# A change to a kernel

A Trainium2 kernel in Tile. Each change is traced through the code before it is run; then its result is given, and at the end why.

## The inputs

From the reference program:

~~~python
kernel_name = 'mk_xattn_ffn_d1_seqx_r2_6088c4'
~~~

The reference program's inputs, by name, type and shape:

~~~text
x: float32 [2, 2048, 512]
ctx_1024: float32 [2, 128, 512]
mask_Bx1xSxS2_fk0: float32 [2, 1, 2048, 128]
L0_xattn_wq_w: float32 [512, 512]
L0_xattn_wq_b: float32 [512]
L0_xattn_wk_w: float32 [512, 512]
L0_xattn_wk_b: float32 [512]
L0_xattn_wv_w: float32 [512, 512]
L0_xattn_wv_b: float32 [512]
L0_xattn_wo_w: float32 [512, 512]
L0_xattn_wo_b: float32 [512]
L0_ffn_w_freq_real: float32 [512, 512]
L0_ffn_w_freq_imag: float32 [512, 512]
L0_ffn_bias: float32 [512]
~~~

## The kernel

This version passes the check below.

~~~python
import math
from contextlib import ExitStack
import concourse.bass as bass
import concourse.tile as tile
from concourse import mybir
from concourse.masks import make_identity
from concourse._compat import with_exitstack
FP = mybir.dt.float32
AF = mybir.ActivationFunctionType
ALU = mybir.AluOpType
AX = mybir.AxisListType
P = 128
LN_EPS = 1e-5
MASKED = -1e9
UNIT = -MASKED
@with_exitstack
def kernel_body(
    ctx: ExitStack,
    tc: tile.TileContext,
    x: bass.AP,
    enc: bass.AP,
    mask: bass.AP,
    wq_w: bass.AP,
    wq_b: bass.AP,
    wk_w: bass.AP,
    wk_b: bass.AP,
    wv_w: bass.AP,
    wv_b: bass.AP,
    wo_w: bass.AP,
    wo_b: bass.AP,
    wf_re: bass.AP,
    wf_im: bass.AP,
    ffn_b: bass.AP,
    dft_cos: bass.AP,
    dft_sin: bass.AP,
    out: bass.AP,
):
    nc = tc.nc
    B, S, D = x.shape
    K = enc.shape[1]
    DH = 32
    H = D // DH
    NC = D // P
    NR = P // DH
    HH = H // 2
    TG = 4
    GQ = TG * P
    assert K == P and S % GQ == 0 and NC == 4 and NR == 4
    SCALE = 1.0 / math.sqrt(DH)
    const = ctx.enter_context(tc.tile_pool(name="const", bufs=1))
    big = ctx.enter_context(tc.tile_pool(name="big", bufs=1))
    work = ctx.enter_context(tc.tile_pool(name="work", bufs=2))
    small = ctx.enter_context(tc.tile_pool(name="small", bufs=4))
    ps_sc = ctx.enter_context(
        tc.tile_pool(name="ps_sc", bufs=2, space=bass.MemoryType.PSUM)
    )
    ps_tp = ctx.enter_context(
        tc.tile_pool(name="ps_tp", bufs=2, space=bass.MemoryType.PSUM)
    )
    ps_mm = ctx.enter_context(
        tc.tile_pool(name="ps_mm", bufs=2, space=bass.MemoryType.PSUM)
    )
    HD = D // 2
    HC = NC // 2
    def big_tile(tag, bufs, name):
        return big.tile([P, NC, D], FP, tag=tag, bufs=bufs, name=name)
    def chunks(rows):
        return rows.rearrange("(c p) n -> p c n", p=P)
    def const_tile(shape, name):
        return const.tile(shape, FP, tag=name, name=name)
    ident = const_tile([P, P], "ident")
    make_identity(nc, ident)
    ctx.enter_context(tc.manual_schedule())
    flip = const_tile([P, P], "flip")
    nc.vector.tensor_copy(flip, ident[:, P - 1 :: -1])
    power = const_tile([P, TG], "power")
    nc.vector.memset(power, -0.5)
    ngroups = B * S // GQ
    last = ngroups - 1
    def place(i):
        return divmod(i * GQ, S)
    rows, groups, masks = {}, {}, {}
    def load_rows(i):
        b, q0 = place(i)
        rows[i] = []
        for t in range(TG):
            xt = work.tile([P, D], FP, tag="rows", bufs=TG, name=f"rows_{i}_{t}")
            nc.sync.dma_start(xt, x[b, q0 + t * P : q0 + (t + 1) * P, :])
            rows[i].append(xt)
    def load_residual(i):
        b, q0 = place(i)
        xs = groups[i] = big_tile("x", 2, f"x_{i}")
        for t in range(TG):
            nc.sync.dma_start(xs[:, t, :], x[b, q0 + t * P : q0 + (t + 1) * P, :])
    def load_mask(i):
        b, q0 = place(i)
        mt = masks[i] = work.tile([P, TG, K], FP, tag="mask", name=f"mask_{i}")
        nc.sync.dma_start(
            mt, mask[b, 0, q0 : q0 + GQ, :].rearrange("(t p) k -> p t k", p=P)
        )
    bk = const_tile([P, NC], "bk")
    bq = const_tile([P, NC], "bq")
    wk = big_tile("qT", 2, "wk")
    wv = big_tile("qT", 2, "wv")
    wq = const_tile([P, NC, D], "wq")
    nc.scalar.dma_start(wk[:, :HC, :], chunks(wk_w[:HD, :]))
    enc_sb = []
    for b in range(B):
        e = work.tile([P, D], FP, tag="norm", bufs=3, name=f"enc_{b}")
        nc.sync.dma_start(e, enc[b])
        enc_sb.append(e)
    nc.sync.dma_start(wk[:, HC:, :], chunks(wk_w[HD:, :]))
    nc.scalar.dma_start(bk, wk_b.rearrange("(c p) -> p c", p=P))
    nc.scalar.dma_start(bq, wq_b.rearrange("(c p) -> p c", p=P))
    nc.scalar.dma_start(wq, chunks(wq_w))
    load_rows(0)
    load_mask(0)
    load_rows(1)
    nc.sync.dma_start(wv, chunks(wv_w))
    bv = const_tile([P, D], "bv")
    nc.sync.dma_start(bv, wv_b.partition_broadcast(P))
    wr = big_tile("x", 2, "wr")
    wi = big_tile("x", 2, "wi")
    row0 = const_tile([1, 2, D], "row0")
    nc.sync.dma_start(row0[:, 0, :], wf_re[0:1, :])
    nc.sync.dma_start(row0[:, 1, :], wf_im[0:1, :])
    nc.sync.dma_start(wr[:, :HC, :], chunks(wf_re[1 : HD + 1, :]))
    nc.sync.dma_start(wr[:, HC:, :], chunks(wf_re[HD:, :]))
    nc.sync.dma_start(wi[:, :HC, :], chunks(wf_im[1 : HD + 1, :]))
    nc.sync.dma_start(wi[:, HC:, :], chunks(wf_im[HD:, :]))
    dft = big_tile("pt", 6, "dft")
    nc.sync.dma_start(dft[:, :HC, :], chunks(dft_cos[HD:, :]))
    nc.sync.dma_start(dft[:, HC:, :], chunks(dft_sin[HD:, :]))
    wo = const_tile([P, NC, D], "wo")
    nc.sync.dma_start(wo, chunks(wo_w))
    bo = const_tile([P, D], "bo")
    nc.sync.dma_start(bo, wo_b.partition_broadcast(P))
    bf = const_tile([P, D], "bf")
    nc.sync.dma_start(bf, ffn_b.partition_broadcast(P))
    def transpose_rows(dst, src, name, eng):
        ps = ps_tp.tile([P, NC, P], FP, tag="tp", name=f"tp_{name}")
        for c in range(NC):
            nc.tensor.transpose(ps[:, c, :], src[:, c * P : (c + 1) * P], ident)
        if eng is nc.scalar:
            nc.scalar.copy(dst, ps)
        else:
            eng.tensor_copy(dst, ps)
    def chain(name, lhs, rhs, width=D):
        ps = ps_mm.tile([P, D], FP, tag="mm", name=name)
        for c in range(NC):
            nc.tensor.matmul(
                ps[:, :width], lhs(c), rhs(c), start=(c == 0), stop=(c == NC - 1)
            )
        return ps[:, :width]
    def statistics(xt, mv, name):
        st = small.tile([P, 6], FP, tag="st", name=f"st_{name}")
        nc.vector.bn_stats(st, xt)
        nc.vector.bn_aggr(mv, st)
    def inverse_deviations(rstd, var):
        nc.gpsimd.tensor_scalar(rstd, var, LN_EPS, None, ALU.add)
        nc.gpsimd.tensor_tensor(rstd, rstd, power[:, : rstd.shape[1]], ALU.pow)
    def normalize(dst, src, mv, rstd):
        nc.vector.tensor_scalar(
            dst, src, mv[:, 0:1], rstd, ALU.subtract, ALU.mult
        )
    rels, stats, xnTs, qTs = {}, {}, {}, {}
    def relative(i, t, eng):
        xt = rows[i][t]
        d = work.tile([P, D], FP, tag="rel", bufs=4, name=f"rel_{i}_{t}")
        eng.tensor_scalar(d, xt, xt[:, 0:1], None, ALU.subtract)
        rels.setdefault(i, []).append(d)
    def query_statistics(i, first, end):
        if first == 0:
            mv = small.tile([P, TG, 2], FP, tag="mv", name=f"mv_{i}")
            rstd = small.tile([P, TG], FP, tag="rstd", name=f"rstd_{i}")
            stats[i] = mv, rstd
        mv, rstd = stats[i]
        for t in range(first, end):
            statistics(rels[i][t], mv[:, t, :], f"a{i}_{t}")
        if i == 0:
            inverse_deviations(rstd[:, first:end], mv[:, first:end, 1])
        elif end == TG:
            inverse_deviations(rstd, mv[:, :, 1])
    def query_norm(i, t):
        mv, rstd = stats[i]
        normalize(rels[i][t], rels[i][t], mv[:, t, :], rstd[:, t : t + 1])
    def query_transposes(i, t):
        if t == 0:
            xnTs[i] = big_tile("xnT", 1, f"xnT_{i}")
        transpose_rows(
            xnTs[i][:, :, t * P : (t + 1) * P], rels[i][t], f"a{i}_{t}", nc.scalar
        )
    class Queries:
        def __init__(self, i, g):
            self.i, self.g = i, g
        def pe(self):
            i, g = self.i, self.g
            if g == 0:
                qTs[i] = big_tile("qT", 2, f"qT_{i}")
            self.ps = chain(
                f"q_{i}_{g}",
                lambda c: wq[:, c, g * P : (g + 1) * P],
                lambda c: xnTs[i][:, c, :],
            )
        def evict(self):
            nc.scalar.activation(
                qTs[self.i][:, self.g, :],
                self.ps,
                AF.Identity,
                bias=bq[:, self.g : self.g + 1],
            )
        on_vector = False
    weights = {}
    def scores(i, t):
        b = place(i)[0]
        sc = [
            ps_sc.tile([P, 2, NC, K], FP, tag="sc", name=f"sc_{i}_{t}_{hf}")
            for hf in range(2)
        ]
        for g in range(NC):
            for r in range(NR):
                rows = slice(r * DH, (r + 1) * DH)
                nc.tensor.matmul(
                    sc[r // 2][:, r % 2, g, :],
                    qTs[i][rows, g, t * P : (t + 1) * P],
                    kT[rows, g, b * K : (b + 1) * K],
                    start=True,
                    stop=True,
                )
        return sc
    class Softmax:
        def __init__(self, i, t, hf, sc):
            self.n = f"{i}_{t}_{hf}"
            self.sc = sc
            self.mrow = masks[i][:, t, :].unsqueeze(1).to_broadcast([P, HH, K])
        def masked(self):
            self.w = work.tile([P, HH, K], FP, tag="w", bufs=5, name=f"w_{self.n}")
            nc.vector.tensor_tensor(
                self.w, self.sc.rearrange("p r g k -> p (r g) k"), self.mrow, ALU.mult
            )
        def maxima(self):
            w = self.w
            nc.vector.scalar_tensor_tensor(w, w, 0.0, w, ALU.is_equal, ALU.subtract)
            self.nmax = small.tile([P, HH], FP, tag="nmax", name=f"nmax_{self.n}")
            nc.vector.tensor_reduce(self.nmax, w, AX.X, ALU.min)
            nc.vector.tensor_scalar(self.nmax, self.nmax, UNIT, None, ALU.mult)
        def exponentials(self):
            w = self.w
            self.den = small.tile([P, HH], FP, tag="den", name=f"den_{self.n}")
            for h in range(HH):
                nc.scalar.activation(
                    w[:, h, :],
                    w[:, h, :],
                    AF.Exp,
                    bias=self.nmax[:, h : h + 1],
                    scale=-UNIT,
                    accum_out=self.den[:, h : h + 1],
                )
        def divided(self):
            w = self.w
            rden = small.tile([P, HH], FP, tag="rden", name=f"rden_{self.n}")
            nc.vector.reciprocal(rden, self.den)
            nc.gpsimd.tensor_tensor(
                w, w, rden.unsqueeze(2).to_broadcast([P, HH, K]), ALU.mult
            )
    pts = {}
    def transposed_weights(i, t, first, end):
        if t == 0 and first == 0:
            pts[i] = [big_tile("pt", 6, f"pt_{i}_{g}") for g in range(NC)]
        ws = weights[i, t]
        for g in range(first, end):
            ps = ps_tp.tile([P, NR, P], FP, tag="tp", name=f"tpw_{i}_{t}_{g}")
            for r in range(NR):
                nc.tensor.transpose(
                    ps[:, r, :], ws[r // 2].w[:, (r % 2) * NC + g, :], ident
                )
            nc.scalar.copy(pts[i][g][:, :, t * P : (t + 1) * P], ps)
    cTs = {}
    def context(i, first, end):
        b = place(i)[0]
        if first == 0:
            cTs[i] = big_tile("cT", 1, f"cT_{i}")
        cT = cTs[i]
        for g in range(first, end):
            ps = ps_mm.tile([P, GQ], FP, tag="mm", name=f"c_{i}_{g}")
            for r in range(NR):
                h = g * NR + r
                nc.tensor.matmul(
                    ps[r * DH : (r + 1) * DH, :],
                    v[:, b, h * DH : (h + 1) * DH],
                    pts[i][g][:, r, :],
                    start=True,
                    stop=True,
                )
            nc.scalar.copy(cT[:, g, :], ps)
    def output_bias(i):
        xs = groups[i]
        for t in range(TG):
            nc.gpsimd.tensor_tensor(xs[:, t, :], xs[:, t, :], bo, ALU.add)
    fstats = {}
    class Project:
        def __init__(self, i, t):
            self.i, self.t = i, t
        def pe(self):
            i, t = self.i, self.t
            self.ps = chain(
                f"o_{i}_{t}",
                lambda c: cTs[i][:, c, t * P : (t + 1) * P],
                lambda c: wo[:, c, :],
            )
        def evict(self):
            xt = groups[self.i][:, self.t, :]
            nc.vector.tensor_tensor(xt, self.ps, xt, ALU.add)
        on_vector = True
    def ffn_statistics(i, t):
        n = f"f{i}_{t}"
        mv = small.tile([P, 2], FP, tag="mvf", name=f"mv_{n}")
        rstd = small.tile([P, 1], FP, tag="rstdf", name=f"rstd_{n}")
        statistics(groups[i][:, t, :], mv, n)
        inverse_deviations(rstd, mv[:, 1:2])
        fstats[i, t] = mv, rstd
    norms, nTs = {}, {}
    def ffn_norm(i, t):
        xt = groups[i][:, t, :]
        mv, rstd = fstats.pop((i, t))
        n = work.tile([P, D], FP, tag="norm", bufs=3, name=f"norm_f{i}_{t}")
        normalize(n, xt, mv, rstd)
        nc.gpsimd.tensor_tensor(xt, xt, bf, ALU.add)
        norms[i, t] = n
    def ffn_transposes(i, t):
        nTs[i, t] = work.tile([P, NC, P], FP, tag="nT", name=f"nT_{i}_{t}")
        transpose_rows(nTs[i, t], norms.pop((i, t)), f"f{i}_{t}", nc.scalar)
    class Ffn:
        def __init__(self, i, t):
            self.i, self.t = i, t
        def pe(self):
            nT = nTs.pop((self.i, self.t))
            self.ps = chain(
                f"y_{self.i}_{self.t}",
                lambda c: nT[:, c, :],
                lambda c: m_ffn[:, c, :],
            )
        def evict(self):
            b, q0 = place(self.i)
            xt = groups[self.i][:, self.t, :]
            nc.vector.tensor_tensor(xt, self.ps, xt, ALU.add)
            nc.sync.dma_start(
                out[b, q0 + self.t * P : q0 + (self.t + 1) * P, :], xt
            )
        on_vector = True
    encT = work.tile([P, NC, B * K], FP, tag="w", bufs=5, name="encT")
    kT = const_tile([P, NC, B * K], "kT")
    v = const_tile([P, B, D], "v")
    def keys():
        nc.scalar.mul(bk, bk, SCALE / UNIT)
        for b in range(B):
            transpose_rows(
                encT[:, :, b * K : (b + 1) * K], enc_sb[b], f"enc_{b}", nc.vector
            )
        for g in range(NC):
            ps = chain(
                f"k_{g}",
                lambda c: wk[:, c, g * P : (g + 1) * P],
                lambda c: encT[:, c, :],
                B * K,
            )
            nc.scalar.activation(
                kT[:, g, :], ps, AF.Identity, bias=bk[:, g : g + 1], scale=SCALE / UNIT
            )
    class Values:
        def __init__(self, b):
            self.b = b
        def pe(self):
            self.ps = chain(
                f"v_{self.b}",
                lambda c: encT[:, c, self.b * K : (self.b + 1) * K],
                lambda c: wv[:, c, :],
            )
        def evict(self):
            nc.vector.tensor_tensor(v[:, self.b, :], self.ps, bv, ALU.add)
        on_vector = True
    m_ffn = const_tile([P, NC, D], "m_ffn")
    half = big_tile("pt", 6, "half")
    cols = big.tile([P, 4, HC, HD], FP, tag="cT", bufs=1, name="cols")
    class FoldRows:
        def __init__(self, name, t, other, sign, c):
            self.name, self.t, self.other, self.sign = name, t, other, sign
            self.c = c
        def pe(self):
            t, c = self.t, self.c
            self.low = ps_mm.tile([P, D], FP, tag="mm", name=f"low_{self.name}_{c}")
            nc.tensor.matmul(
                self.low, flip, t[:, HC - 1 - c, :], start=True, stop=True
            )
        def evict(self):
            t, c = self.t, self.c
            total, high = t[:, HC - 1 - c, :], t[:, HC + c, :]
            nc.vector.tensor_tensor(total, self.low, high, ALU.add)
            if c == 0:
                nc.vector.tensor_copy(total[0:1, :], high[0:1, :])
            nc.vector.tensor_tensor(high, high, self.low, ALU.subtract)
            if c == 0:
                nc.vector.tensor_scalar(
                    high[0:1, :], row0[:, self.other, :], self.sign, None, ALU.mult
                )
        on_vector = True
    def fold_columns():
        up, down = slice(HD + 1, D), slice(HD - 1, 0, -1)
        rp, rm, ip, im = wr[:, :HC, :], wr[:, HC:, :], wi[:, :HC, :], wi[:, HC:, :]
        for k, (x1, x2, op, first) in enumerate(
            (
                (rp[:, :, up], rp[:, :, down], ALU.add, rp[:, :, HD : HD + 1]),
                (im[:, :, up], im[:, :, down], ALU.add, im[:, :, HD : HD + 1]),
                (ip[:, :, down], ip[:, :, up], ALU.subtract, rp[:, :, 0:1]),
                (rm[:, :, up], rm[:, :, down], ALU.subtract, im[:, :, 0:1]),
            )
        ):
            nc.vector.tensor_tensor(cols[:, k, :, 1:], x1, x2, op)
            nc.vector.tensor_copy(cols[:, k, :, 0:1], first)
    class Half:
        def __init__(self, what, g):
            self.what, self.g = what, g
        def pe(self):
            what, g = self.what, self.g
            self.ps = chain(
                f"half_{what}_{g}",
                lambda i: cols[
                    :,
                    2 * what + i // HC,
                    HC - 1 - i if i < HC else i - HC,
                    g * P : (g + 1) * P,
                ],
                lambda i: dft[:, i, :],
            )
        def evict(self):
            nc.scalar.copy(half[:, self.what * HC + self.g, :], self.ps)
        on_vector = False
    class FfnMatrix:
        def __init__(self, g):
            self.g = g
        def pe(self):
            g = self.g
            self.ps = chain(
                f"m_{g}",
                lambda i: half[:, i, g * P : (g + 1) * P],
                lambda i: dft[:, i, :],
            )
        def evict(self):
            nc.scalar.mul(m_ffn[:, self.g, :], self.ps, 1.0 / D)
        on_vector = False
    carried = []
    def run(job):
        job.pe()
        job.evict()
    def call(work):
        for f, *args in work:
            f(*args)
    def slot(i, t, chains, turned=None, early=(), pool=(), on_a=(), on_b=(), on_c=(), end=()):
        first, second, third = chains
        sc = scores(i, t)
        halves = weights[i, t] = [Softmax(i, t, hf, sc[hf]) for hf in range(2)]
        halves[0].masked()
        while carried:
            carried.pop(0).evict()
        call(pool)
        call(early)
        halves[0].maxima()
        def start(job):
            if job:
                job.pe()
                if not job.on_vector:
                    job.evict()
        def finish(job):
            if job and job.on_vector:
                job.evict()
        start(first)
        if turned:
            transposed_weights(*turned, 0, NC // 2)
        halves[0].exponentials()
        halves[1].masked()
        finish(first)
        call(on_a)
        halves[1].maxima()
        start(second)
        if turned:
            transposed_weights(*turned, NC // 2, NC)
        halves[1].exponentials()
        halves[0].divided()
        finish(second)
        call(on_b)
        if third:
            third.pe()
            if end:
                third.evict()
            else:
                carried.append(third)
        call(end)
        halves[1].divided()
        call(on_c)
    keys()
    for t in range(TG):
        relative(0, t, nc.vector)
        query_statistics(0, t, t + 1)
        if t > 0:
            query_norm(0, t - 1)
    query_norm(0, TG - 1)
    for t in range(TG):
        query_transposes(0, t)
        relative(1, t, nc.gpsimd)
    query_statistics(1, 0, TG)
    for t in range(TG):
        query_norm(1, t)
    folds = [
        FoldRows(name, w, other, sign, c)
        for name, w, other, sign in (("wr", wr, 1, -1.0), ("wi", wi, 0, 1.0))
        for c in range(HC)
    ]
    for g in range(NC):
        run(Queries(0, g))
        if g > 0:
            run(folds[g - 1])
    halves_of = [Half(what, g) for what in range(2) for g in range(HC)]
    m = [FfnMatrix(g) for g in range(NC)]
    none = [None] * TG
    for i in range(ngroups):
        p, pp, n, nn = i - 1, i - 2, i + 1, i + 2
        has_n, has_nn = n <= last, nn <= last
        q = [Queries(n, g) for g in range(NC)] if has_n else none
        q_nn = Queries(nn, 0) if has_nn else None
        o = [Project(p, t) for t in range(TG)] if p >= 0 else none
        f_pp = [Ffn(pp, t) for t in range(TG)] if pp >= 0 else none
        f_p = Ffn(p, 0) if p >= 0 else None
        if i == 0:
            first, second = [Values(0), Values(1), q[0]], [q[1], q[2], q[3]]
            third, fourth = halves_of[:3], [halves_of[3], m[0], q_nn]
        else:
            if i == 1:
                first, second = [m[1], m[2], q[1]], [q[2], q[3], m[3]]
            else:
                first, second = [f_pp[1], f_pp[2], q[1]], [q[2], q[3], f_pp[3]]
            third, fourth = o[:3], [o[3], f_p, q_nn]
            if not has_n:
                first, second = [f_pp[1], f_pp[2], None], [f_pp[3], o[0], None]
                third, fourth = [o[1], o[2], None], [o[3], f_p, None]
        def ahead(*work):
            return list(work) if has_nn else []
        def behind(*work):
            return list(work) if p >= 0 else []
        def before(*work):
            return list(work) if pp >= 0 else []
        call(ahead((load_rows, nn)))
        if has_n:
            load_mask(n)
        call(before((load_residual, p)))
        slot(
            i,
            0,
            first,
            turned=(p, TG - 1) if p >= 0 else None,
            early=(
                [(query_transposes, n, t) for t in range(TG)]
                if i == 0
                else before((ffn_transposes, pp, 1), (ffn_transposes, pp, 2))
            ),
            pool=ahead(*[(relative, nn, t, nc.gpsimd) for t in range(TG)]),
            on_b=before((ffn_norm, pp, 3)) + ahead((query_statistics, nn, 0, 2)),
            on_c=ahead((query_statistics, nn, 2, TG)),
            end=(
                [(run, folds[3])] if i == 0 else [(context, p, 0, 2 if has_n else NC)]
            ),
        )
        slot(
            i,
            1,
            second,
            turned=(i, 0),
            early=(behind((context, p, 2, NC)) if has_n else [])
            + before((ffn_transposes, pp, 3)),
            pool=behind((output_bias, p)) if p > 0 else [],
            on_b=([(fold_columns,)] if i == 0 else [])
            + ahead((query_norm, nn, 0), (query_norm, nn, 1)),
        )
        if i == 0:
            load_residual(0)
            nc.vector.memset(dft[0:1, HC, :], 1.0)
        slot(
            i,
            2,
            third,
            turned=(i, 1),
            early=ahead((query_transposes, nn, 0), (query_transposes, nn, 1)),
            pool=behind((output_bias, p)) if p == 0 else [],
            on_b=behind((ffn_statistics, p, 0))
            + ahead((query_norm, nn, 2), (query_norm, nn, 3))
            + behind((ffn_norm, p, 0)),
            on_c=behind((ffn_statistics, p, 1)),
        )
        if i == last:
            load_residual(last)
        slot(
            i,
            3,
            fourth,
            turned=(i, 2),
            early=ahead((query_transposes, nn, 2), (query_transposes, nn, 3))
            + behind((ffn_transposes, p, 0)),
            on_a=behind((ffn_statistics, p, 2)),
            on_b=behind((ffn_statistics, p, 3), (ffn_norm, p, 1)),
            on_c=behind((ffn_norm, p, 2)),
        )
    while carried:
        carried.pop(0).evict()
    p = last - 1
    f = [Ffn(p, t) for t in range(TG)]
    ffn_transposes(p, 1)
    ffn_transposes(p, 2)
    run(f[1])
    ffn_norm(p, 3)
    run(f[2])
    ffn_transposes(p, 3)
    output_bias(last)
    run(f[3])
    transposed_weights(last, TG - 1, 0, NC)
    context(last, 0, NC)
    o = [Project(last, t) for t in range(TG)]
    f = [Ffn(last, t) for t in range(TG)]
    for t in range(TG):
        run(o[t])
        ffn_statistics(last, t)
        ffn_norm(last, t)
        if t >= 2:
            ffn_transposes(last, t - 2)
    for t in range(TG):
        run(f[t])
        if t + 2 < TG:
            ffn_transposes(last, t + 2)
_INS = [
    "x",
    "ctx_1024",
    "mask_Bx1xSxS2_fk0",
    "L0_xattn_wq_w",
    "L0_xattn_wq_b",
    "L0_xattn_wk_w",
    "L0_xattn_wk_b",
    "L0_xattn_wv_w",
    "L0_xattn_wv_b",
    "L0_xattn_wo_w",
    "L0_xattn_wo_b",
    "L0_ffn_w_freq_real",
    "L0_ffn_w_freq_imag",
    "L0_ffn_bias",
]
def kernel(**inputs):
    import numpy as np
    import concourse.bacc as bacc
    from concourse.bass_utils import run_bass_kernel_spmd
    arrays = {f"in_{n}_dram": np.ascontiguousarray(inputs[n]) for n in _INS}
    d = arrays["in_x_dram"].shape[-1]
    turn = np.arange(d)
    angle = 2.0 * np.pi * (np.outer(turn, turn) % d) / d
    arrays["dft_cos_dram"] = np.cos(angle).astype(np.float32)
    arrays["dft_sin_dram"] = np.sin(angle).astype(np.float32)
    nc = bacc.Bacc("TRN2", target_bir_lowering=False, num_devices=1)
    args = [
        nc.dram_tensor(n, a.shape, mybir.dt.from_np(a.dtype), kind="ExternalInput").ap()
        for n, a in arrays.items()
    ]
    shape = arrays["in_x_dram"].shape
    args.append(nc.dram_tensor("out_0_dram", shape, FP, kind="ExternalOutput").ap())
    with tile.TileContext(nc) as tc:
        kernel_body(tc, *args)
    r = run_bass_kernel_spmd(nc, [arrays], core_ids=[0])
    return r.results[0]["out_0_dram"]
~~~

## The check

Each version is built for the chip and then run in the instruction-level simulator with its race detector on. The run must end, and the outputs must be finite and agree with the reference within bounds. A version can fail by a data race, a semaphore race, a deadlock, NaN or inf, wrong values, a read of memory that it has not written, or a refusal by the build. The simulator fills memory that was never written with NaN and refuses most reads of bytes that still belong to an earlier tile. Tile gives a tile its slot at its first write; tiles of one tag take their slots in the order in which the code first writes them, while other ready work may be reordered; a deadlock over slots is found when the kernel is built.

## Change 1, to the kernel above

~~~diff
--- before.py
+++ after.py
@@ -343,7 +343,9 @@
         def evict(self):
             b, q0 = place(self.i)
             xt = groups[self.i][:, self.t, :]
-            nc.vector.tensor_tensor(xt, self.ps, xt, ALU.add)
+            nc.vector.scalar_tensor_tensor(
+                xt, self.ps, 1.0 / D, xt, ALU.mult, ALU.add
+            )
             nc.sync.dma_start(
                 out[b, q0 + self.t * P : q0 + (self.t + 1) * P, :], xt
             )
@@ -415,39 +417,49 @@
                 (rm[:, :, up], rm[:, :, down], ALU.subtract, im[:, :, 0:1]),
             )
         ):
-            nc.vector.tensor_tensor(cols[:, k, :, 1:], x1, x2, op)
-            nc.vector.tensor_copy(cols[:, k, :, 0:1], first)
-    class Half:
-        def __init__(self, what, g):
-            self.what, self.g = what, g
+            nc.gpsimd.tensor_tensor(cols[:, k, :, 1:], x1, x2, op)
+            nc.gpsimd.tensor_copy(cols[:, k, :, 0:1], first)
+    class Mirrored:
+        def __init__(self, name, lhs, dst):
+            self.name, self.lhs, self.dst = name, lhs, dst
         def pe(self):
-            what, g = self.what, self.g
-            self.ps = chain(
-                f"half_{what}_{g}",
-                lambda i: cols[
-                    :,
-                    2 * what + i // HC,
-                    HC - 1 - i if i < HC else i - HC,
-                    g * P : (g + 1) * P,
-                ],
-                lambda i: dft[:, i, :],
+            ps = ps_mm.tile([P, D], FP, tag="mm", name=self.name)
+            even, self.odd = ps[:, : HD + 1], ps[:, HD + 1 :]
+            for i in range(NC):
+                nc.tensor.matmul(
+                    even if i < HC else self.odd,
+                    self.lhs(i),
+                    dft[:, i, : HD + 1] if i < HC else dft[:, i, 1:HD],
+                    start=(i % HC == 0),
+                    stop=(i % HC == HC - 1),
+                )
+            one = ps_tp.tile([P, 1], FP, tag="tp", name=f"one_{self.name}")
+            nc.tensor.matmul(one, self.lhs(HC), ident[:, 0:1], start=True, stop=True)
+            add = small.tile([P, 1], FP, tag="add", name=f"add_{self.name}")
+            nc.scalar.copy(add, one)
+            nc.scalar.activation(
+                self.dst[:, : HD + 1], even, AF.Identity, bias=add
             )
         def evict(self):
-            nc.scalar.copy(half[:, self.what * HC + self.g, :], self.ps)
-        on_vector = False
-    class FfnMatrix:
-        def __init__(self, g):
-            self.g = g
-        def pe(self):
-            g = self.g
-            self.ps = chain(
-                f"m_{g}",
-                lambda i: half[:, i, g * P : (g + 1) * P],
-                lambda i: dft[:, i, :],
-            )
-        def evict(self):
-            nc.scalar.mul(m_ffn[:, self.g, :], self.ps, 1.0 / D)
-        on_vector = False
+            low, high = self.dst[:, 1:HD], self.dst[:, D - 1 : HD : -1]
+            nc.vector.tensor_tensor(high, low, self.odd, ALU.subtract)
+            nc.vector.tensor_tensor(low, low, self.odd, ALU.add)
+        on_vector = True
+    def half_of(what, g):
+        return Mirrored(
+            f"half_{what}_{g}",
+            lambda i: cols[
+                :,
+                2 * what + i // HC,
+                HC - 1 - i if i < HC else i - HC,
+                g * P : (g + 1) * P,
+            ],
+            half[:, what * HC + g, :],
+        )
+    def m_of(g):
+        return Mirrored(
+            f"m_{g}", lambda i: half[:, i, g * P : (g + 1) * P], m_ffn[:, g, :]
+        )
     carried = []
     def run(job):
         job.pe()
@@ -517,10 +529,9 @@
     ]
     for g in range(NC):
         run(Queries(0, g))
-        if g > 0:
-            run(folds[g - 1])
-    halves_of = [Half(what, g) for what in range(2) for g in range(HC)]
-    m = [FfnMatrix(g) for g in range(NC)]
+        run(folds[g])
+    h = [half_of(what, g) for what in range(2) for g in range(HC)]
+    m = [m_of(g) for g in range(NC)]
     none = [None] * TG
     for i in range(ngroups):
         p, pp, n, nn = i - 1, i - 2, i + 1, i + 2
@@ -531,11 +542,11 @@
         f_pp = [Ffn(pp, t) for t in range(TG)] if pp >= 0 else none
         f_p = Ffn(p, 0) if p >= 0 else None
         if i == 0:
-            first, second = [Values(0), Values(1), q[0]], [q[1], q[2], q[3]]
-            third, fourth = halves_of[:3], [halves_of[3], m[0], q_nn]
+            first, second = [q[0], Values(0), Values(1)], [q[1], q[2], h[0]]
+            third, fourth = [h[3], q[3], None], [m[0], m[1], q_nn]
         else:
             if i == 1:
-                first, second = [m[1], m[2], q[1]], [q[2], q[3], m[3]]
+                first, second = [m[2], m[3], q[1]], [q[2], q[3], None]
             else:
                 first, second = [f_pp[1], f_pp[2], q[1]], [q[2], q[3], f_pp[3]]
             third, fourth = o[:3], [o[3], f_p, q_nn]
@@ -564,10 +575,9 @@
             ),
             pool=ahead(*[(relative, nn, t, nc.gpsimd) for t in range(TG)]),
             on_b=before((ffn_norm, pp, 3)) + ahead((query_statistics, nn, 0, 2)),
-            on_c=ahead((query_statistics, nn, 2, TG)),
-            end=(
-                [(run, folds[3])] if i == 0 else [(context, p, 0, 2 if has_n else NC)]
-            ),
+            on_c=ahead((query_statistics, nn, 2, TG))
+            + ([(fold_columns,)] if i == 0 else []),
+            end=behind((context, p, 0, 2 if has_n else NC)),
         )
         slot(
             i,
@@ -577,18 +587,18 @@
             early=(behind((context, p, 2, NC)) if has_n else [])
             + before((ffn_transposes, pp, 3)),
             pool=behind((output_bias, p)) if p > 0 else [],
-            on_b=([(fold_columns,)] if i == 0 else [])
-            + ahead((query_norm, nn, 0), (query_norm, nn, 1)),
+            on_b=ahead((query_norm, nn, 0), (query_norm, nn, 1)),
+            end=[(run, h[1])] if i == 0 else [],
         )
         if i == 0:
             load_residual(0)
-            nc.vector.memset(dft[0:1, HC, :], 1.0)
         slot(
             i,
             2,
             third,
             turned=(i, 1),
-            early=ahead((query_transposes, nn, 0), (query_transposes, nn, 1)),
+            early=ahead((query_transposes, nn, 0), (query_transposes, nn, 1))
+            + ([(run, h[2])] if i == 0 else []),
             pool=behind((output_bias, p)) if p == 0 else [],
             on_b=behind((ffn_statistics, p, 0))
             + ahead((query_norm, nn, 2), (query_norm, nn, 3))
~~~

### Trace

1. Hunks in order.
- `Ffn.evict`: the vector add becomes `scalar_tensor_tensor(xt, self.ps, 1.0 / D, xt, ...)`; touches tag "mm" PSUM and `x_i`.
- `fold_columns`: moves from vector to gpsimd; reads `wr`, `wi`, writes `cols`.
- `Half`/`FfnMatrix` become `Mirrored`: one "mm" bank split into 257 and 255 columns, a new "tp" tile `one`, a new small tag "add", output built by scalar and vector.
- Before the main loop: all four folds run after the four `Queries(0, g)`.
- Job lists for i=0 and i=1 are reordered: `q[0]` now comes before `Values(0)` and `Values(1)`.
- `fold_columns` moves to `on_c` of slot (0,0); `run(folds[3])` leaves `end`, and `context` stays there under `behind`.
- `h[1]` goes to `end` of slot (0,1), `h[2]` to `early` of slot (0,2); the `dft[0:1, HC, :]` memset is removed.

2. `Ffn.evict`: is the factor applied once? `FfnMatrix.evict` used to multiply by `1.0 / D`; `Mirrored` does not, and every `Ffn` job passes through the new evict. The result is (n·M)/D + xt. One operand is PSUM and one is SBUF, and an immediate scalar sits between them, so at most one tensor input comes from PSUM.

3. `fold_columns` on gpsimd: all operands (`wr`, `wi`, `cols`) are SBUF, so the Trainium skill's "SBUF — State Buffer" engine access covers them. Data stays on its own partitions. `folds[0..3]` are all issued before slot (0,0), so every folded byte has a writer ahead of it. `cols` has tag "cT" with one slot, and `cT_0` is first written at i=1, after `h[3]`.

4. `Mirrored` arithmetic, D=512, HD=256. `even` is columns 0..256, and `odd` is 257..511, 255 wide. The cosine rows give n=0..256; the sine operand `dft[:, i, 1:HD]` is n=1..255, also 255 wide. `high` runs 511 down to 257, 255 elements, pairing n with 512−n. Cosine is even in that reflection and sine is odd: high = low − odd, then low = low + odd. `high` reads `low` before `low` is overwritten, both on vector and tracked.

5. Does the lost memset matter? Row 0 of chunk HC of `dft` is sin(πn), about 1e-16 at most. Formerly it held ones, so row 0 of `lhs(HC)` was added to every column. Now `one` = lhs(HC)ᵀ·`ident[:, 0:1]`, which selects row 0 of `lhs(HC)`, and `bias=add` adds it to columns 0..256, from where `high` inherits it. The values agree.

6. Does the second `start` damage the first group? Odd starts at i=2 in the same bank, clearing the written bits. The Trainium skill's "PSUM — Partial Sum Buffer" says bits, not data, are cleared; even finished at i=1, so its sums remain. `one` lies in a "tp" bank of its own. PSUM stays 4+2+2 banks.

7. Tag "pt", six slots: `dft`, `half` and four `pt_0_g` fit in any order. `pt_1_g` can take the slots of `pt_0` after `context(0, 2, NC)`. No shortage there.

8. Tag "qT", two slots: first writes are `wk`, `wv`, `qT_0`, `qT_1`. `wk` is last read in `keys()`, so `qT_0` takes its slot. `qT_1` then needs either `wv` or `qT_0` to be released. `wv` is last read by `Values(1).pe`; `qT_0` is last read by `scores(0, 3)`. The first write of `qT_1` is `Queries(1, 0).evict`, a scalar `activation`. With the old list `[Values(0), Values(1), q[0]]`, both readers preceded it. In the new list `[q[0], Values(0), Values(1)]` it precedes them. Can the engines still go round it?

9. Slot (0,0) by engine under `tc.manual_schedule()`, `carried` empty, `turned` None.
- PE: scores, four `query_transposes(1, t)`, the q_1_0 chain, the v_0 chain, then the v_1 chain.
- Scalar: transpose copies, the eviction of q_1_0 into `qT_1`, then `halves[0].exponentials()`, then `halves[1].exponentials()`.
- Vector: `halves[0].masked()` and `maxima()`, `halves[1].masked()` and `maxima()`, `reciprocal(rden, self.den)` from `halves[0].divided()`, then `finish(second)`, which is `Values(0).evict`.

The call that places scalar's eviction is `start(first)`: since `Queries.on_vector` is False, `job.evict()` runs there, ahead of `halves[0].exponentials()`.

10. Following the waits. Scalar stands at the q_1_0 eviction until `wv` is released, hence until the v_1 chain reads `wv`. Tag "mm" has two slots: q_1_0 holds one until scalar evicts it, and v_0 holds the other until vector evicts it. The v_1 chain needs one of them. Vector reaches `Values(0).evict` only after `reciprocal`, which needs `den` from `halves[0].exponentials()`, and that sits behind the blocked scalar eviction.

So scalar waits on PE's v_1, PE waits on "mm", one holder waits on scalar directly and the other through vector on scalar. The alternative release, `qT_0`, needs PE to get past v_1 to `scores(0, 3)`. The cycle has no exit when each engine keeps its written order.

11. Could scalar run the exponentials first? That would free `den`, then v_0's bank, then v_1, then `wv`. It needs the scalar stream to be reordered, which `manual_schedule()` appears to rule out; its body is not printed. The passing version does contain writes ahead of their slot's readers; one case is `load_rows(1)` before `relative(0, ...)`, but that one sits on the sync queue, and the readers of `rows_0` need nothing behind it: `wk`, `enc` and the mask are earlier. That pattern is a plain wait; the new one is a closed loop.

12. Remaining places. `early` of slot (0,2) runs `h[2]`, whose `one` takes a "tp" slot that scalar frees by the `add` copy. `h[3]` evicts at `finish(first)` before m[0] in slot 3. At i=1, m[2] and m[3] finish in slot 0, before `Ffn(0, 0)` reads `m_ffn` in slot 3 of i=1. `dft` and `half` are thus free early enough.

13. Weighing: the arithmetic, bank use and new operand placements hold. The fault met first is the slot cycle on "qT" and "mm" in slot (0,0), caused by putting `q[0]` ahead of both `Values`. It arises on every run with written engine order, and Tile would report it while building. The forecast is a deadlock; the only doubt is whether scalar work may overtake the blocked eviction.

Verdict before the run: it deadlocks (chance of passing: 9 in 100).

### Result

The version deadlocked.

~~~text
DeadlockException: Deadlock detected!
Tile x_0_575 (needed by I-576, InstDMACopy from kernel.py::94) is waiting for a slot of tag 'x' of pool 'big' (bufs=2); all of that tag's slots are held by wi_123, wr_122.
Tile qT_1_382 (needed by I-388, InstActivation from kernel.py::206) is waiting for a slot of tag 'qT' of pool 'big' (bufs=2); all of that tag's slots are held by qT_0_270, wv_90.
Tile v_1_430 (needed by I-431, InstMatmult from kernel.py::151) is waiting for a slot of tag 'mm' of pool 'ps_mm' (bufs=2); all of that tag's slots are held by q_1_0_383, v_0_404.
If the tiles on a line above must be live at the same time, raise bufs= for their tag or give some of them another tag.
  line 680, in kernel: with tile.TileContext(nc) as tc:
~~~

## Trying a fix

Step 10 found it: `qT_1_382` waits on `wv_90` and `qT_0_270`, `v_1_430` on `q_1_0_383` and `v_0_404`; `x_0_575` is a separate wait on the folds. Both `Values` must precede `q[0]`. Likewise `q[3]` is put ahead of `query_transposes(2, 0)`, since "xnT" has one slot; `h[0]` moves instead.

~~~diff
--- before.py
+++ after.py
@@ -543,6 +543,6 @@
         f_p = Ffn(p, 0) if p >= 0 else None
         if i == 0:
-            first, second = [q[0], Values(0), Values(1)], [q[1], q[2], h[0]]
-            third, fourth = [h[3], q[3], None], [m[0], m[1], q_nn]
+            first, second = [Values(0), Values(1), q[0]], [q[1], q[2], q[3]]
+            third, fourth = [h[3], h[0], None], [m[0], m[1], q_nn]
         else:
             if i == 1:
~~~

The v_1 chain now gets the bank that `Values(0).evict` frees, and `wv` is released before `qT_1` is first written. `q[3]` reads `xnT_1` before slot (0,2) refills "xnT". All four `h` jobs still precede `m[0]`, and `cols` is released before `cT_0`. Six "pt" tiles still fit. The remaining risk is the never yet simulated arithmetic and the split bank in `Mirrored`, which recounts as correct. Chance of passing: 86 in 100.

The patched version passed the check.

The run confirms that the patched order builds and passes; it was not run on a chip. It cures the fault and gives up only `q[0]` first and `h[0]` in slot (0,1). "the v_1 chain now gets the bank": `q_1_0` takes it. "a separate wait": it follows from the same stall, through `divided()`. "Both `Values` must precede": by the code `[Values(0), q[0], Values(1)]` also closes no loop. No run tested the `q[3]` move alone.

## Why change 1 failed

Slot release by last reader decides the case, under each engine's written order; the code and the message show it together. The order `[Values(0), Values(1), q[0]]` protected these lines before: both reads of `wv` came ahead of the write of `qT_1`.

The same rule covers "xnT", by the code alone. With `q[3]` in slot (0,2) and a group 2, scalar waits at the first copy into `xnT_2` while two "tp" tiles are held; `one` of `h[2]` stops PE ahead of the last read of `xnT_1`.

On a chip. The build stops while the instructions are being ordered, so no program exists and nothing reaches a chip.

The trace in hindsight. The forecast was right, and steps 8 to 10 decided it. One detail of step 1 is false: the folds do not all run after the four `Queries(0, g)`, since the loop runs `run(Queries(0, g))` and `run(folds[g])` in turn; nothing later rests on it, because all four folds still come before slot (0,0). Step 11 rested on the unprinted body of `manual_schedule()`; the result settles that doubt, since scalar work did not overtake the blocked eviction. The trace did not list the `x_0` wait, which only follows from the same stall. Step 12 looked at `h[2]` and the "tp" slots but missed that `q[3]` had moved behind the refill of "xnT". The patched version moves it back, so no run showed that fault.

To carry over. When jobs are reordered under a manual schedule, check for each tile's first write that, for at least one of the tiles holding its slots, the last readers are not queued behind that write, following the other engines and PSUM slots they need. Check every job that moved, since the first loop can hide another.
